# A change to a kernel

A Trainium2 kernel in raw Bass. Each change is traced through the code before it is run; then its result is given, and at the end why.

## The inputs

From the reference program:

~~~python
kernel_name = 'mk_vit_tower_d1_tok_img768_r4_e5d518'
~~~

The reference program's inputs, by name, type and shape:

~~~text
x: float32 [16, 2, 128, 128]
L0_tok_proj_w: float32 [192, 512]
L0_tok_proj_b: float32 [192]
L0_tok_pos_emb: float32 [1, 64, 192]
L0_attn_in_proj_w: float32 [768, 192]
L0_attn_conv_w: float32 [384, 1, 4]
L0_attn_conv_b: float32 [384]
L0_attn_x_proj_w: float32 [80, 384]
L0_attn_dt_proj_w: float32 [384, 48]
L0_attn_dt_proj_b: float32 [384]
L0_attn_A_log: float32 [384, 16]
L0_attn_D: float32 [384]
L0_attn_out_proj_w: float32 [192, 384]
L0_attn_alpha: float32 [384]
L0_attn_feature_gating: float32 [384]
L0_ffn_gate_w: float32 [8, 192]
L0_ffn_w1: float32 [8, 512, 192]
L0_ffn_w2: float32 [8, 192, 512]
L0_ffn_w3: float32 [8, 512, 192]
L0_ffn_ws1: float32 [512, 192]
L0_ffn_ws2: float32 [192, 512]
L0_ffn_ws3: float32 [512, 192]
~~~

## The kernel

This version passes the check below. Parts that the changes do not touch are left out, as marked.

~~~python
import numpy as np
import concourse.bass as bass
import concourse.mybir as mybir
from concourse.alu_op_type import AluOpType as ALU
from contextlib import ExitStack
F32 = mybir.dt.float32
F32R = mybir.dt.float32r
I32 = mybir.dt.int32
U32 = mybir.dt.uint32
ACT = mybir.ActivationFunctionType
AX = mybir.AxisListType
B, C_IN, IMG, PATCH = 16, 2, 128, 16
S = (IMG // PATCH) ** 2
D = 192
DA, DB = 128, D - 128
PD = C_IN * PATCH * PATCH
PK = PD // 128
T = B * S
TT = T // 128
G = 2
GT = T // G
GB = B // G
TPG = TT // G
I = 384
IC = I // 128
N = 16
R = 48
K = 4
NQ = 4
Q = N // NQ
E = 8
HID = 512
# ... lines 33 to 38 stand in the diff
def program(nc, xT_d, projT_d, projb_d, pos_d, inT_d, par_d, xpT_d, dtT_d, outT_d, gateT_d, w13T_d, w2T_d, out_d):
    ctx = ExitStack()
    with ctx:
        def sb(name, shape, dt=F32):
            return ctx.enter_context(nc.sbuf_tensor(name, shape, dt))
# ... lines 44 to 51 stand in the diff
        at = [front_at]
        def place(name, shape, dt=F32):
            size = -(-4 * int(np.prod(shape[1:])) // 32) * 32
            t = nc.alloc_sbuf_tensor_at(name, shape, dt, offset=at[0])
            at[0] += size
            return t
# ... lines 58 to 65 left out
        at[0] = front_at
# ... lines 67 to 70 left out
        at[0] = scan_at
# ... lines 72 to 75 left out
        states = place("states", [128, 3, NQ * GT])
        bc = place("bc", [128, 2, 2, NQ, GT])
        assert at[0] <= scan_at + 4 * (E + 1) * W13
        at[0] = scan_at
        w13 = place("w13", [128, E + 1, 3, 2 * HID], F32R)
# ... lines 81 to 84 left out
        gateTa = sb("gateTa", [DA, E])
        gateTb = sb("gateTb", [DB, E])
        w2_at = -(-nc.sbuf_base // 32) * 32
        w2 = sb("w2", [128, E + 1, HC * D])
        ident = sb("ident", [128, 128])
        ones = sb("ones", [128, 128])
        before = sb("before", [128, 128])
        iota_i = sb("iota_i", [128, SLOT_TILES], I32)
        iota = sb("iota", [128, SLOT_TILES])
# ... lines 94 to 100 stand in the diff
        rstd = sb("rstd", [128, TT])
        xnT = sb("xnT", [128, 2, T])
        ssm = sb("ssm", [R + 2 * N, G, GT])
        sg_at = -(-nc.sbuf_base // 32) * 32
        sg = sb("sg", [128, G, IC, GT])
        lg = sb("lg", [128, TT, E])
        sc = sb("sc", [128, TT, E])
        red = sb("red", [128, 4, TT])
# ... lines 109 to 115 stand in the diff
        rank = sb("rank", [128, TT, E])
        cnt = sb("cnt", [128, E])
        gt = sb("gt", [128, E * TT])
        ntile = sb("ntile", [128, E])
        tend = sb("tend", [128, E])
        base = sb("base", [128, E])
# ... lines 122 to 129 stand in the diff
        ysb = sb("ysb", [128, 2, D])
        at[0] = sg_at
        sa = place("sa", [128, 2, HID])
# ... lines 133 to 145 stand in the diff
        def state(r):
            return states[:, r, :]
# ... lines 148 to 151 left out
        ld_w2 = sem("ld_w2")
        raw_ld = [sem(f"raw_ld{r}") for r in range(STAGE)]
        high_ok = sem("high_ok")
        low_ok = [sem(f"low_ok{half}") for half in range(2)]
# ... lines 156 to 165 left out
        xn_tr = sem("xn_tr")
        xnT_ok = sem("xnT_ok")
# ... lines 168 to 184 left out
        u_ok = sem("u_ok")
        decay_free = sem("decay_free")
        state_free = sem("state_free")
        decay_ok = sem("decay_ok")
# ... lines 189 to 191 left out
        y_ok = sem("y_ok")
        op_mm = sem("op_mm")
# ... lines 194 to 199 stand in the diff
        mcum_ok = sem("mcum_ok")
        rank_mm = sem("rank_mm")
# ... lines 202 to 204 left out
        xs_ld = [sem(f"xs_ld{r}") for r in range(2)]
        xs_tr = sem("xs_tr")
        x_high_ok = sem("x_high_ok")
# ... lines 208 to 212 left out
        hm_tr = sem("hm_tr")
        hT_ok = sem("hT_ok")
# ... lines 215 to 236 stand in the diff
            act.wait_ge(raw_ld[v % STAGE], raw_count(v))
            act.activation(w13[:, e, 2 * half, :], raw[:, v % STAGE, :], ACT.Copy).then_inc(high_ok, 1)
        def raw_count(v):
            return 16 * sum(1 + HALVES[x][1] for x in range(v % STAGE, v + 1, STAGE))
# ... lines 241 to 246 stand in the diff
        def wait(eng, signal, count):
            if not isinstance(count, int) or count > 0:
                eng.wait_ge(signal, count)
        block = ctx.enter_context(nc.Block())
        def stage_loop(eng, parts, between=None):
            def step(s, r, ends):
# ... lines 253 to 265 stand in the diff
        def _(sp):
            xT_v = xT_d.rearrange("(k p) t -> p k t", p=128)
            sp.dma_start(xT[:, :, 0:GT], xT_v[:, :, 0:GT]).then_inc(ld_x[0], 16)
            sp.dma_start(xT[:, :, GT:T], xT_v[:, :, GT:T]).then_inc(ld_x[1], 16)
            def load_half(v):
                e, half = HALVES[v]
                old = v - STAGE
                wait(sp, low_ok[old % 2], old // 2 + 1)
                if half == 0:
                    sp.dma_start(raw[:, v % STAGE, :], w13T_d[e, 0:DA, :]).then_inc(raw_ld[v % STAGE], 16)
                else:
                    for rows in (slice(0, DB), slice(DB, 128)):
                        sp.dma_start(raw[rows, v % STAGE, :], w13T_d[e, DA:D, :]).then_inc(raw_ld[v % STAGE], 16)
# ... lines 279 to 283 left out
            for g in range(G):
                sp.wait_ge(ssm_ok, g + 1)
# ... lines 286 to 288 left out
                if g == 0:
                    sp.wait_ge(patch_mm, TT)
                    sp.wait_ge(bc_st[0], 32)
                    for r in range(2):
                        load_quad(r, r)
            for e in range(E + 1):
                sp.dma_start(w2[:, e, :].rearrange("p (c d) -> p c d", c=HC),
                             w2T_d[e].rearrange("(c p) d -> p c d", p=128)).then_inc(ld_w2, 16)
            sp.wait_ge(dt_lin, IC * G)
            for v in range(STAGE):
                load_half(v)
            sp.wait_ge(bc_st[1], 32)
            with sp.Fori(0, G * Q // 2 - 1) as zz:
                for r in range(2):
                    sp.wait_ge(cs_ok, zz * (2 * IC) + IC * (r + 1))
                    load_quad(zz * 2 + (r + 2), r)
# ... lines 305 to 332 stand in the diff
            chain(pool.tensor_scalar(veps[:, sl], mv[:, sl, 1], EPS, 1.0, ALU.add, ALU.mult))
            pool.tensor_tensor(rstd[:, sl], veps[:, sl], neghalf[:, :], ALU.pow).then_inc(rstd_ok, 1)
        def scan_inputs(pool, g):
            with pool.Fori(0, Q // 2) as jj:
                for r in range(2):
                    pool.wait_ge(bc_ld[r], 32 * (Q // 2) * g + 32 + jj * 32)
                    for i in range(IC):
                        n = r * IC + i
                        pool.wait_ge(state_free, STEPS * g + n + 1 + jj * (2 * IC))
                        pool.tensor_tensor(
                            state(n % 3).rearrange("p (n t) -> p n t", n=NQ),
                            u[:, g, i, :].unsqueeze(1).to_broadcast([128, NQ, GT]),
                            bc[:, r, 0, :, :], ALU.mult).then_inc(dbu_ok, 1)
        @block.gpsimd
        def _(pool):
            link = [0]
            def chain(ins):
                link[0] += 1
                ins.then_inc(pool_c, 1)
                pool.wait_ge(pool_c, link[0])
            chain(pool.memset(ident[:, :], 0.0))
            pool.affine_select(out=ident[:, :], in_=ident[:, :], compare_op=ALU.not_equal, fill=1.0, base=0,
                               pattern=[[-1, 128]], channel_multiplier=1).then_inc(ident_ok, 1)
            pool.memset(neghalf[:, :], -0.5).then_inc(ident_ok, 1)
            chain(pool.memset(before[:, :], 1.0))
            pool.affine_select(out=before[:, :], in_=before[:, :], compare_op=ALU.is_gt, fill=0.0, base=0,
# ... lines 359 to 369 stand in the diff
                    pool.wait_ge(dt_ok, IC * g + i + 1)
# ... lines 371 to 381 stand in the diff
                for k in range(2):
# ... lines 383 to 403 stand in the diff
            def chain(ins):
                link[0] += 1
                ins.then_inc(act_c, 1)
                act.wait_ge(act_c, link[0])
            act.dma_start(projT[:, :, :], projT_d.rearrange("(k p) d -> p k d", p=128)).then_inc(ld_proj, 16)
            act.dma_start(projb[:, :], projb_d.partition_broadcast(128)).then_inc(ld_proj, 16)
            for half in range(2):
                act.dma_start(posb[half * S:(half + 1) * S, :], pos_d).then_inc(ld_proj, 16)
            act.dma_start(inTa[:, :], inT_d[0:DA, :]).then_inc(ld_par, 16)
            act.dma_start(inTb[:, :], inT_d[DA:D, :]).then_inc(ld_par, 16)
            act.dma_start(par[:, :, :], par_d.rearrange("(i p) n -> p i n", p=128)).then_inc(ld_par, 16)
            act.dma_start(xpT[:, :, :], xpT_d.rearrange("(i p) n -> p i n", p=128)).then_inc(ld_mid, 16)
            act.dma_start(dtT[:, :], dtT_d).then_inc(ld_mid, 16)
            act.dma_start(outT[:, :, :], outT_d.rearrange("(i p) n -> p i n", p=128)).then_inc(ld_mid, 16)
# ... lines 418 to 426 stand in the diff
            act.wait_ge(pads_ok, 1)
            for g in range(G):
                transposed_to_sbuf(act, g)
                for m in range(2 * IC):
                    n = 2 * IC * g + m
                    act.wait_ge(in_mm, n + 1)
                    if m < IC:
                        act.activation(hp[:, g, m, :, K - 1:],
                                       ps[:, 4 + n % 4, :].rearrange("p (b s) -> p b s", b=GB),
                                       ACT.Copy).then_inc(hidden_ok, 1)
                    else:
                        act.activation(sg[:, g, m - IC, :], ps[:, 4 + n % 4, :], ACT.Silu).then_inc(hidden_ok, 1)
# ... lines 439 to 456 left out
            for g in range(G):
                act.wait_ge(dt_ok, IC * (g + 1))
                with act.Fori(0, Q // 2) as jj:
                    for n in range(2 * IC):
                        r, i = n // IC, n % IC
                        act.wait_ge(decay_free, STEPS * g + n + 1 + jj * (2 * IC))
                        for q in range(NQ):
                            last = act.activation(
                                decay(n % 2)[:, q, :, 1:],
# ... lines 466 to 476 stand in the diff
                    source = xnT[:, :, 128 * s:128 * (s + 1)]
                else:
                    act.wait_ge(xs_tr, s + (1 - TT))
                    source = ps[:, 4, 0:256].rearrange("p (k n) -> p k n", k=2)
                act.activation(xs_high[:, r, :, :], source, ACT.Copy).then_inc(x_high_ok, 1)
            def silu(s, r):
                act.wait_ge(up_a, s + 1)
                wait(act, hm_ok, s - 1)
                act.activation(sa[:, r, :], ps[:, r, :], ACT.Silu).then_inc(sa_ok, 1)
            def h_copy(s, r):
                act.wait_ge(hm_tr, s + 1)
# ... lines 488 to 503 stand in the diff
            def chain(ins):
                link[0] += 1
                ins.then_inc(dve_c, 1)
                dve.wait_ge(dve_c, link[0])
            def layer_norm(n):
                tiles = range(TPG * (n % G), TPG * (n % G) + TPG)
                for t in tiles:
                    last = dve.bn_stats(stats[:, t, :], h0[:, t, :])
                chain(last)
                for t in tiles:
                    last = dve.bn_aggr(mv[:, t, :], stats[:, t, :])
                last.then_inc(aggr_ok, 1)
            def normed(n):
# ... lines 517 to 523 stand in the diff
            dve.memset(hp[:, :, :, :, 0:K - 1].rearrange("p g i b s -> p (g i b) s"), 0.0).then_inc(pads_ok, 1)
            dve.wait_ge(ld_proj, 64)
            chain(dve.tensor_tensor(posb[:, :], posb[:, :], projb[:, :], ALU.add))
            for g in range(G):
                for t in range(TPG * g, TPG * (g + 1)):
                    dve.wait_ge(patch_mm, t + 1)
                    dve.tensor_tensor(h0[:, t, :], ps[:, t % 2, 0:D], posb[:, :], ALU.add).then_inc(h0_ok, 1)
                if g:
                    normed(0)
                dve.wait_ge(h0_ok, TPG * (g + 1))
# ... lines 534 to 539 left out
            def scan_coefficients(g):
                dve.wait_ge(xp_mm, g + 1)
                dve.tensor_copy(ssm[:, g, :], ps[0:R + 2 * N, 0, :]).then_inc(ssm_ok, 1)
# ... lines 543 to 561 left out
            for i in range(IC):
                dve.tensor_scalar(diagD[:, i, :], ident[:, :], par[:, i, P_D:P_D + 1], None, ALU.mult).then_inc(diag_ok, 1)
            scan_coefficients(1)
            for g in range(G):
                for i in range(IC):
# ... lines 567 to 569 left out
                    end = dt[:, g, i, S - 1::S]
                    dve.tensor_scalar(end, end, par[:, i, P_ALPHA:P_ALPHA + 1], None, ALU.mult).then_inc(dt_ok, 1)
            dve.wait_ge(expA_ok, 1)
            dve.tensor_scalar(negA[:, :, :], negA[:, :, :], -1.0, None, ALU.mult).then_inc(negA_ok, 1)
            for g in range(G):
                with dve.Fori(0, Q // 2) as jj:
                    for n in range(2 * IC):
                        r, i = n // IC, n % IC
                        s = STEPS * g + n
                        dve.wait_ge(decay_ok, s + 1 + jj * (2 * IC))
                        dve.wait_ge(dbu_ok, s + 1 + jj * (2 * IC))
                        dve.tensor_tensor_scan(state(n % 3), decays[:, n % 2, :], state(n % 3), 0.0,
                                               ALU.mult, ALU.add).then_inc(decay_free, 1)
                        dve.wait_ge(decay_free, s + 3 + jj * (2 * IC))
                        dve.tensor_tensor(state(n % 3), state(n % 3),
                                          bc[:, r, 1, :, :].rearrange("p n t -> p (n t)"),
                                          ALU.mult).then_inc(cs_ok, 1)
            dve.wait_ge(hidden_ok, 2 * IC * G)
            for g in range(G):
                dve.wait_ge(state_free, STEPS * (g + 1) + 3)
                for i in range(IC):
                    dve.tensor_tensor(sg[:, g, i, :], ps[:, YBANK[g] + i, :], sg[:, g, i, :], ALU.mult).then_inc(yevac, 1)
                dve.wait_ge(yevac, IC * (g + 1))
                for i in range(IC):
                    end = sg[:, g, i, S - 1::S]
                    dve.tensor_scalar(end, end, par[:, i, P_FG:P_FG + 1], None, ALU.mult).then_inc(y_ok, 1)
            dve.wait_ge(xn_tr, G)
            for g in range(G):
                for t in range(TPG * g, TPG * (g + 1)):
                    dve.wait_ge(op_mm, t + 1)
                    dve.tensor_tensor(h0[:, t, :], ps[:, OBANK[t % 2], 0:D], h0[:, t, :], ALU.add).then_inc(h1_ok, 1)
                if g:
# ... lines 602 to 614 stand in the diff
            def top_two():
                dve.wait_ge(lexp_ok, 1)
                chain(dve.tensor_reduce(red[:, 1, :], sc[:, :, :], AX.X, ALU.add))
                chain(dve.reciprocal(red[:, 1, :], red[:, 1, :]))
                chain(dve.tensor_tensor(sc[:, :, :], sc[:, :, :], over_e(red[:, 1, :]), ALU.mult))
                for t in range(TT):
                    last = dve.max(m8[:, t, :], sc[:, t, :])
                chain(last)
                for t in range(TT):
                    last = dve.max_index(ix[:, t, :], m8[:, t, :], sc[:, t, :])
                chain(last)
            def one_hots():
                for k in range(2):
                    last = dve.tensor_copy(ixf[:, k, :], ix[:, :, k])
                chain(last)
                for k in range(2):
                    last = dve.tensor_tensor(hot[:, k, :, :], iota[:, 0:E].unsqueeze(1).to_broadcast([128, TT, E]),
# ... lines 632 to 635 left out
                for t in range(TT):
                    ins = dve.tensor_tensor(mcum[:, t + 1, :], mcum[:, t, :], msum[:, t, :], ALU.add)
# ... lines 638 to 640 left out
                        ins.then_inc(mcum_ok, 1)
            def token_weights():
# ... lines 643 to 650 stand in the diff
                dve.tensor_copy(rank[:, :, :], ps[:, 7, RANKS:RANKS + TT * E].rearrange("p (t e) -> p t e", t=TT))
                chain(dve.tensor_copy(cnt[:, :], ps[:, 7, RANKS + TT * E:RANKS + (TT + 1) * E]))
                gt_v = gt[:, :].rearrange("p (e k) -> p e k", k=TT)
                chain(dve.tensor_tensor(gt_v, cnt[:, :].unsqueeze(2).to_broadcast([128, E, TT]),
                                        steps[:, :].unsqueeze(1).to_broadcast([128, E, TT]), ALU.is_gt))
                chain(dve.tensor_reduce(ntile[:, :], gt_v, AX.X, ALU.add))
# ... lines 657 to 663 stand in the diff
                    last = dve.tensor_tensor(hot[:, k, :, :], hot[:, k, :, :], rank[:, :, :], ALU.mult)
                chain(last)
                chain(dve.tensor_reduce(posf[:, :, :], hot[:, :, :, :], AX.X, ALU.add))
                dve.tensor_copy(pos_i[:, :, :], posf[:, :, :]).then_inc(pos_ok, 1)
# ... lines 668 to 677 stand in the diff
                    source = xnT[:, :, 128 * s:128 * (s + 1)]
                else:
                    source = ps[:, 4, 0:256].rearrange("p (k n) -> p k n", k=2)
                dve.tensor_tensor(xs_low[:, r, :, :], source, xs_high[:, r, :, :].bitcast(F32),
                                  ALU.subtract).then_inc(x_low_ok, 1)
            def gated(s, r):
                dve.wait_ge(up_c, s + 1)
                dve.wait_ge(sa_ok, s + 1)
# ... lines 686 to 714 stand in the diff
                g = n % G
# ... lines 716 to 726 stand in the diff
                if t % TPG == 0:
                    pe.wait_ge(ld_x[t // TPG], 16)
                if t >= 2:
                    pe.wait_ge(h0_ok, t - 1)
                for k in range(PK):
                    last = pe.matmul(ps[:, t % 2, 0:D], xT[:, k, 128 * t:128 * (t + 1)], projT[:, k, :],
                                     start=(k == 0), stop=(k == PK - 1))
                last.then_inc(patch_mm, 1)
            pe.wait_ge(ident_ok, 2)
            for g in range(G):
                transposes(g)
                pe.wait_ge(xnT_ok, 2 * (g + 1))
# ... lines 739 to 750 left out
            pe.wait_ge(xnT_ok, 2 * G)
            for g in range(G):
                pe.wait_ge(h_ok, g + 1)
                for i in range(IC):
                    last = pe.matmul(ps[0:R + 2 * N, 0, :], xpT[:, i, :], h[:, g, i, :], start=(i == 0), stop=(i == IC - 1))
                last.then_inc(xp_mm, 1)
# ... lines 757 to 763 left out
            for g in range(G):
# ... lines 765 to 767 left out
                with pe.Fori(0, Q // 2) as jj:
                    for n in range(2 * IC):
                        pe.wait_ge(cs_ok, STEPS * g + n + 1 + jj * (2 * IC))
                        for q in range(NQ):
                            last = pe.matmul(ps[:, YBANK[g] + n % IC, :], ident[:, :], state(n % 3)[:, q * GT:(q + 1) * GT],
                                             start=False, stop=True, skip_group_check=True)
                        last.then_inc(state_free, 1)
            for t in range(TT):
# ... lines 776 to 778 left out
                if t >= 2:
                    pe.wait_ge(h1_ok, t - 1)
                for i in range(IC):
# ... lines 782 to 796 stand in the diff
                pe.wait_ge(xs_ld[r], s * 8 + (16 - 8 * r - 8 * TT))
# ... lines 798 to 823 stand in the diff
                for c in range(HC):
# ... lines 825 to 854 stand in the diff
           L0_attn_alpha, L0_attn_feature_gating, L0_ffn_gate_w, L0_ffn_w1, L0_ffn_w2, L0_ffn_w3,
           L0_ffn_ws1, L0_ffn_ws2, L0_ffn_ws3):
    import concourse.bacc as bacc
    from concourse.bass_utils import run_bass_kernel_spmd
# ... lines 859 to 866 stand in the diff
        "projT": a(L0_tok_proj_w).T,
        "projb": a(L0_tok_proj_b),
        "pos": a(L0_tok_pos_emb)[0],
        "inT": a(L0_attn_in_proj_w).T,
        "params": np.concatenate([a(L0_attn_conv_w)[:, 0], col(L0_attn_conv_b), col(L0_attn_dt_proj_b),
                                  a(L0_attn_A_log), col(L0_attn_D), col(L0_attn_alpha),
                                  col(L0_attn_feature_gating)], axis=1),
        "xpT": a(L0_attn_x_proj_w).T,
        "dtT": a(L0_attn_dt_proj_w).T,
# ... lines 876 to 882 stand in the diff
    args = [nc.dram_tensor("in_" + n, laid[n].shape, F32, kind="ExternalInput").ap() for n in _ARRAYS]
    out = nc.dram_tensor("out", (T, D), F32, kind="ExternalOutput").ap()
    program(nc, *args, out)
    r = run_bass_kernel_spmd(nc, [{"in_" + n: v for n, v in laid.items()}], core_ids=[0])
    return r.results[0]["out"].reshape(B, S, D)
~~~

## The check

Each version is built for the chip and then run in the instruction-level simulator with its race detector on. The run must end, and the outputs must be finite and agree with the reference within bounds. A version can fail by a data race, a semaphore race, a deadlock, NaN or inf, wrong values, a read of memory that it has not written, or a refusal by the build. The simulator fills memory that was never written with NaN and refuses most reads of bytes that still belong to an earlier tile.

## Change 1, to the kernel above

~~~diff
--- before.py
+++ after.py
@@ -33,6 +33,8 @@
 HC = HID // 128
 SLOT_TILES = 2 * T // 128 + E
 TILES = TT + SLOT_TILES
+ROW = 2 * DA + 4
+FIRST_EXPERT, WEIGHT, TOKEN = 2 * DA, 2 * DA + 1, 2 * DA + 3
 EPS = 1e-5
 PARAMS = K + 1 + 1 + N + 1 + 1 + 1
 P_CW, P_CB, P_DTB, P_A, P_D, P_ALPHA, P_FG = 0, K, K + 1, K + 2, K + 2 + N, K + 3 + N, K + 4 + N
@@ -44,8 +46,8 @@
         def sem(name):
             return ctx.enter_context(nc.semaphore(name))
         bc_d = nc.dram_tensor("bc_scratch", [2, G * N, GT], F32).ap()
-        rows_d = nc.dram_tensor("rows_scratch", [TILES * 128, 2 * DA], F32).ap()
-        y_d = nc.dram_tensor("y_scratch", [TILES * 128, D], F32).ap()
+        rows_d = nc.dram_tensor("rows_scratch", [SLOT_TILES * 128, ROW], F32).ap()
+        sum_d = nc.dram_tensor("sum_scratch", [T + 128, D], F32).ap()
         STAGE = 3
         front_at = -(-nc.sbuf_base // 32) * 32
         sb("front_memory", [128, 3584])
@@ -94,7 +96,7 @@
         steps = sb("steps", [128, TT])
         neghalf = sb("neghalf", [128, TPG])
         h0 = sb("h0", [128, TT, D])
-        xn = sb("xn", [128, TT, 2 * DA])
+        xn = sb("xn", [128, TT, ROW])
         stats = sb("stats", [128, TT, 6])
         mv = sb("mv", [128, TT, 2])
         veps = sb("veps", [128, TT])
@@ -109,7 +111,6 @@
         m8 = sb("m8", [128, TT, 8])
         ix = sb("ix", [128, TT, 8], U32)
         ixf = sb("ixf", [128, 2, TT])
-        wk = sb("wk", [128, 2, TT])
         hot = sb("hot", [128, 2, TT, E])
         msum = sb("msum", [128, TT, E])
         mcum = sb("mcum", [128, TT + 1, E])
@@ -122,8 +123,14 @@
         posf = sb("posf", [128, 2, TT])
         pos_i = sb("pos_i", [128, 2, TT], I32)
         tcmp = sb("tcmp", [128, SLOT_TILES, E])
-        tef = sb("tef", [128, TILES])
-        te = sb("te", [128, TILES], I32)
+        tef = sb("tef", [128, SLOT_TILES])
+        te = sb("te", [128, SLOT_TILES], I32)
+        token_i = sb("token_i", [128, TT + 1], I32)
+        info = sb("info", [128, SLOT_TILES, ROW - 2 * DA])
+        chosen = sb("chosen", [128, 2, SLOT_TILES])
+        weight = sb("weight", [128, SLOT_TILES])
+        token = sb("token", [128, SLOT_TILES], I32)
+        token_r = sb("token_r", [128, 2], I32)
         xs = sb("xs", [128, 2, 2 * DA])
         xs_high = sb("xs_high", [128, 2, 2, 128], F32R)
         xs_low = sb("xs_low", [128, 2, 2, 128], F32R)
@@ -133,13 +140,10 @@
         hm = place("hm", [128, 2, HID])
         hT = place("hT", [128, 2, HC, 128])
         assert at[0] <= sg_at + 4 * G * IC * GT
-        at[0] = w2_at
-        yg = [place(f"yg{k}", [128, TT, D])[:, :, :] for k in range(3)]
-        assert at[0] <= w2_at + 4 * (E + 1) * HC * D
         xT = bc[:, :, :, :, :].rearrange("p a b q t -> p (a b q t)")[:, 0:PK * T].rearrange("p (k t) -> p k t", k=PK)
         hp = decays[:, :, :].rearrange("p r n -> p (r n)")[:, 0:G * IC * GB * (S + K - 1)].rearrange(
             "p (g i b s) -> p g i b s", g=G, i=IC, b=GB)
-        zeros = states[:, 0, 0:4 * 2 * DA]
+        zeros = states[:, 0, 0:4 * ROW].rearrange("p (s d) -> p s d", s=4)
         ps = ctx.enter_context(nc.psum_tensor("ps", [128, 8, 512], F32))
         def decay(r):
             return decays[:, r, :].rearrange("p (n b s) -> p n b s", n=NQ, b=GB)
@@ -194,6 +198,7 @@
         h1_ok = sem("h1_ok")
         zero_ok = sem("zero_ok")
         zero_st = sem("zero_st")
+        ids_ok = sem("ids_ok")
         lg_mm = sem("lg_mm")
         lmax_ok = sem("lmax_ok")
         lexp_ok = sem("lexp_ok")
@@ -215,22 +220,23 @@
         down_mm = sem("down_mm")
         ysb_ok = sem("ysb_ok")
         y_st = [sem(f"y_st{r}") for r in range(2)]
-        sh_ld = sem("sh_ld")
-        gat_ld = sem("gat_ld")
-        fin_ok = sem("fin_ok")
+        info_ld = sem("info_ld")
+        slots_ok = sem("slots_ok")
+        token_ok = sem("token_ok")
+        sum_st = sem("sum_st")
         out_st = sem("out_st")
         STEPS = Q * IC
         YBANK = (4, 1)
         OBANK = (0, 7)
         RANKS = 256
         rows_v = rows_d.rearrange("(s p) d -> s p d", p=128)
-        y_v = y_d.rearrange("(s p) d -> s p d", p=128)
-        out_v = out_d.rearrange("(s p) d -> s p d", p=128)
-        HALVES = [(e, half) for e in (E, *range(E)) for half in range(2)]
+        sum_v = sum_d.rearrange("(s p) d -> s p d", p=128)
+        HALVES = [(e, half) for e in range(E + 1) for half in range(2)]
         FIRST = 4
-        BEFORE_SCATTER = 10
+        FIRST_LATE = 0
+        BEFORE_SCATTER = 8
         def halves_at(s):
-            first = FIRST + 2 * (s + 1)
+            first = FIRST + 2 * (s - FIRST_LATE)
             return range(max(first, FIRST), min(first + 2, len(HALVES)))
         def high_part(act, v):
             e, half = HALVES[v]
@@ -241,6 +247,7 @@
         def low_part(eng, v):
             e, half = HALVES[v]
             eng.wait_ge(high_ok, v + 1)
+            wait(eng, low_ok[half], v // 2)
             rows = slice(DB * half, 128)
             eng.tensor_tensor(w13[rows, e, 1 + half, :], raw[rows, v % STAGE, :],
                               w13[rows, e, 2 * half, :].bitcast(F32), ALU.subtract).then_inc(low_ok[half], 1)
@@ -253,13 +260,13 @@
                 for lag, part in parts:
                     if not ends or 0 <= s + lag < TILES:
                         part(s + lag, (r + lag) % 2)
-            for s in range(-2, TT):
+            for s in range(-2, TT + 2):
                 if between:
                     between(s)
                 step(s, s % 2, True)
-            with eng.Fori(0, (TILES - TT - 2) // 2) as j:
+            with eng.Fori(0, (TILES - TT - 4) // 2) as j:
                 for r in range(2):
-                    step(j * 2 + (r + TT), r, False)
+                    step(j * 2 + (r + TT + 2), r, False)
             for s in range(TILES - 2, TILES + 1):
                 step(s, s % 2, True)
         @block.sync
@@ -305,28 +312,25 @@
             for v in range(STAGE, len(HALVES)):
                 load_half(v)
             def load_rows(n, r):
-                wait(sp, xs_tr, n - 1 - TT)
-                sp.dma_start(xs[:, r, :], rows_v[n]).then_inc(xs_ld[r], 16)
-            def store_result(n, r):
+                wait(sp, xs_tr, n - 1)
+                sp.dma_start(xs[:, r, :], rows_v[n][:, 0:2 * DA]).then_inc(xs_ld[r], 16)
+            def store_shared(n):
                 sp.wait_ge(ysb_ok, n + 1)
-                sp.dma_start(y_v[n], ysb[:, r, :]).then_inc(y_st[r], 16)
-            AHEAD = 4
-            for n in range(TT - AHEAD):
-                store_result(n, n % 2)
+                sp.dma_start(sum_v[n], ysb[:, n % 2, :]).then_inc(y_st[n % 2], 16)
+            for n in range(TT // 2):
+                store_shared(n)
             sp.wait_ge(scat_st, 16 * 2 * TT)
-            for n in range(TT, TT + 2):
-                load_rows(n, n % 2)
-                store_result(n - AHEAD, n % 2)
+            for n in range(2):
+                load_rows(n, n)
+            sp.dma_start(info[:, :, :], rows_v[:, :, 2 * DA:].rearrange("s p d -> p s d")).then_inc(info_ld, 16)
+            for n in range(TT // 2, TT):
+                store_shared(n)
             with sp.Fori(0, SLOT_TILES // 2 - 1) as j:
                 for r in range(2):
-                    load_rows(j * 2 + (r + TT + 2), r)
-                    store_result(j * 2 + (r + TT + 2 - AHEAD), r)
-            for n in range(TILES - AHEAD, TILES):
-                store_result(n, n % 2)
-            for r in range(2):
-                sp.wait_ge(y_st[r], 16 * TT // 2)
-            sp.dma_start(yg[2], y_v[0:TT].rearrange("s p d -> p s d")).then_inc(sh_ld, 16)
-            sp.wait_ge(sh_ld, 16)
+                    load_rows(j * 2 + (r + 2), r)
+            sp.wait_ge(sum_st, 16 * (1 + SLOT_TILES))
+            sp.dma_start(out_d, sum_d[0:T, :]).then_inc(out_st, 16)
+            sp.wait_ge(out_st, 16)
         def inverse_deviation(pool, chain, n):
             pool.wait_ge(aggr_ok, n + 1)
             sl = slice(TPG * (n % G), TPG * (n % G) + TPG)
@@ -359,11 +363,15 @@
                                pattern=[[1, 128]], channel_multiplier=-1).then_inc(consts_ok, 1)
             pool.memset(ones[:, :], 1.0).then_inc(consts_ok, 1)
             pool.iota(iota_i[:, :], pattern=[[1, SLOT_TILES]], base=0, channel_multiplier=0).then_inc(consts_ok, 1)
-            pool.memset(zeros[:, :], 0.0).then_inc(zero_ok, 1)
+            chain(pool.iota(token_i[:, :], pattern=[[128, TT + 1]], base=0, channel_multiplier=1))
+            pool.tensor_copy(xn[:, :, TOKEN], token_i[:, 0:TT]).then_inc(ids_ok, 1)
+            chain(pool.memset(zeros[:, :, :], 0.0))
+            pool.tensor_copy(zeros[:, :, TOKEN], token_i[:, TT:TT + 1].to_broadcast([128, 4])).then_inc(zero_ok, 1)
             pool.wait_ge(ident_ok, 2)
             for g in range(G):
                 inverse_deviation(pool, chain, g)
             pool.wait_ge(zero_st, 16 * (SLOT_TILES // 4))
+            pool.wait_ge(sum_st, 16)
             pool.sem_inc(state_free, 3)
             for g in range(G):
                 for i in range(IC):
@@ -371,11 +379,13 @@
                     pool.tensor_tensor(u[:, g, i, :], dt[:, g, i, :], h[:, g, i, :], ALU.mult).then_inc(u_ok, 1)
                 pool.wait_ge(u_ok, IC * (g + 1))
                 scan_inputs(pool, g)
-            pool.wait_ge(state_free, G * STEPS + 3)
-            low_part(pool, 0)
+            for v in range(FIRST):
+                wait(pool, low_ok[(v - 1) % 2], (v + 1) // 2)
+                low_part(pool, v)
+            pool.wait_ge(low_ok[1], FIRST // 2)
             for g in range(G):
                 inverse_deviation(pool, chain, G + g)
-            for v in range(2, BEFORE_SCATTER, 2):
+            for v in range(FIRST, BEFORE_SCATTER, 2):
                 low_part(pool, v)
             pool.wait_ge(pos_ok, 1)
             for t in range(TT):
@@ -383,21 +393,26 @@
                     pool.indirect_dma_start(
                         out=rows_d, out_offset=bass.IndirectOffsetOnAxis(ap=pos_i[:, k, t:t + 1], axis=0),
                         in_=xn[:, t, :], in_offset=None).then_inc(scat_st, 16)
-            for v in range(BEFORE_SCATTER, len(HALVES), 2):
-                low_part(pool, v)
+            def add_result(n, s, r):
+                pool.tensor_copy(token_r[:, r:r + 1], token[:, n]).then_inc(token_ok, 1)
+                pool.wait_ge(ysb_ok, s + 1)
+                pool.wait_ge(sum_st, s * 16 + 16 * (1 - TT))
+                pool.wait_ge(token_ok, s + (1 - TT))
+                pool.indirect_dma_start(
+                    out=sum_d, out_offset=bass.IndirectOffsetOnAxis(ap=token_r[:, r:r + 1], axis=0),
+                    in_=ysb[:, r, :], in_offset=None, compute_op=ALU.add).then_inc(sum_st, 16)
+            pool.wait_ge(slots_ok, 1)
             for r in range(2):
-                pool.wait_ge(y_st[r], 16 * (TILES // 2))
-            for t in range(TT):
-                for k in range(2):
-                    pool.indirect_dma_start(
-                        out=yg[k][:, t, :], out_offset=None, in_=y_d,
-                        in_offset=bass.IndirectOffsetOnAxis(ap=pos_i[:, k, t:t + 1], axis=0)).then_inc(gat_ld, 16)
+                pool.wait_ge(y_st[r], 16 * TT // 2)
+            with pool.Fori(0, SLOT_TILES // 2) as j:
+                for r in range(2):
+                    add_result(bass.ds(j * 2 + r, 1), j * 2 + (r + TT), r)
         def transposed_to_sbuf(act, n):
             g = n % G
             act.wait_ge(xn_tr, n + 1)
-            end = DB if n < G else 128
-            act.activation(xnT[:, 0, g * GT:(g + 1) * GT], ps[:, 2, :], ACT.Copy).then_inc(xnT_ok, 1)
-            act.activation(xnT[0:end, 1, g * GT:(g + 1) * GT], ps[0:end, 3, :], ACT.Copy).then_inc(xnT_ok, 1)
+            bank, end = (2, DB) if n < G else (4, 128)
+            act.activation(xnT[:, 0, g * GT:(g + 1) * GT], ps[:, bank, :], ACT.Copy).then_inc(xnT_ok, 1)
+            act.activation(xnT[0:end, 1, g * GT:(g + 1) * GT], ps[0:end, bank + 1, :], ACT.Copy).then_inc(xnT_ok, 1)
         @block.scalar
         def _(act):
             link = [0]
@@ -418,9 +433,9 @@
             act.dma_start(gateTa[:, :], gateT_d[0:DA, :]).then_inc(ld_mid, 16)
             act.dma_start(gateTb[:, :], gateT_d[DA:D, :]).then_inc(ld_mid, 16)
             act.wait_ge(zero_ok, 1)
-            for z in range(SLOT_TILES // 4):
-                act.dma_start(rows_v[TT + 4 * z:TT + 4 * z + 4].rearrange("s p d -> p s d"),
-                              zeros[:, :].rearrange("p (s d) -> p s d", s=4)).then_inc(zero_st, 16)
+            for z in range(0, SLOT_TILES, 4):
+                act.dma_start(rows_v[z:z + 4].rearrange("s p d -> p s d"), zeros[:, :, :]).then_inc(zero_st, 16)
+            act.dma_start(sum_v[TT], zeros[:, 0, 0:D]).then_inc(sum_st, 16)
             def conv_silu(g):
                 act.wait_ge(conv_ok, g + 1)
                 act.activation(h[:, g, :, :], u[:, g, :, :], ACT.Silu).then_inc(h_ok, 1)
@@ -466,11 +481,12 @@
                                 dt[:, g, i, :].rearrange("p (b s) -> p b s", b=GB)[:, :, 1:], ACT.Exp,
                                 scale=negA[:, i, :].rearrange("p (j r q) -> p j r q", r=2, q=NQ)[:, jj, r, q:q + 1])
                         last.then_inc(decay_ok, 1)
-            act.wait_ge(state_free, G * STEPS + 3)
+            act.wait_ge(u_ok, IC * G)
+            act.wait_ge(decay_ok, G * STEPS)
+            act.wait_ge(state_free, STEPS + 3 + 1)
             for v in range(FIRST):
                 high_part(act, v)
-            for g in range(G):
-                transposed_to_sbuf(act, G + g)
+            transposed_to_sbuf(act, G)
             def x_high(s, r):
                 wait(act, up_c, s - 1)
                 if isinstance(s, int) and s < TT:
@@ -488,16 +504,15 @@
                 act.activation(hT[:, r, :, :], ps[:, 5, :].rearrange("p (c n) -> p c n", c=HC),
                                ACT.Copy).then_inc(hT_ok, 1)
             def between(s):
-                if s == -1:
+                if s == FIRST_LATE:
+                    act.wait_ge(state_free, G * STEPS + 3)
+                if s == 0:
+                    transposed_to_sbuf(act, G + 1)
                     act.wait_ge(lmax_ok, 1)
                     act.activation(sc[:, :, :], lg[:, :, :], ACT.Exp).then_inc(lexp_ok, 1)
                 for v in halves_at(s):
                     high_part(act, v)
-            stage_loop(act, [(2, x_high), (1, silu), (0, h_copy)], between)
-            for t in range(TT):
-                act.wait_ge(fin_ok, t + 1)
-                act.dma_start(out_v[t], h0[:, t, :]).then_inc(out_st, 16)
-            act.wait_ge(out_st, 16 * TT)
+            stage_loop(act, [(1, silu), (2, x_high), (0, h_copy)], between)
         @block.vector
         def _(dve):
             link = [0]
@@ -517,7 +532,7 @@
                 dve.wait_ge(rstd_ok, n + 1)
                 for t in range(TPG * (n % G), TPG * (n % G) + TPG):
                     if n >= G:
-                        dve.tensor_scalar(xn[:, t, D:], h0[:, t, DA:], mv[:, t, 0:1], rstd[:, t:t + 1],
+                        dve.tensor_scalar(xn[:, t, D:2 * DA], h0[:, t, DA:], mv[:, t, 0:1], rstd[:, t:t + 1],
                                           ALU.subtract, ALU.mult)
                     dve.tensor_scalar(xn[:, t, 0:D], h0[:, t, :], mv[:, t, 0:1], rstd[:, t:t + 1],
                                       ALU.subtract, ALU.mult).then_inc(xn_ok, 1)
@@ -602,13 +617,12 @@
                     normed(G)
                 dve.wait_ge(h1_ok, TPG * (g + 1))
                 layer_norm(G + g)
-            normed(G + 1)
-            for v in range(1, FIRST, 2):
-                low_part(dve, v)
             def over_e(ap):
                 return ap.unsqueeze(2).to_broadcast([128, TT, E])
+            def second_rows():
+                normed(G + 1)
             def shifted_logits():
-                dve.wait_ge(lg_mm, 1)
+                dve.wait_ge(lg_mm, G)
                 chain(dve.tensor_copy(lg[:, :, :], ps[:, 7, 0:TT * E].rearrange("p (t e) -> p t e", t=TT)))
                 chain(dve.tensor_reduce(red[:, 0, :], lg[:, :, :], AX.X, ALU.max))
                 dve.tensor_tensor(lg[:, :, :], lg[:, :, :], over_e(red[:, 0, :]), ALU.subtract).then_inc(lmax_ok, 1)
@@ -643,8 +657,10 @@
                 chain(dve.tensor_tensor(red[:, 2, :], m8[:, :, 0], m8[:, :, 1], ALU.add))
                 chain(dve.tensor_scalar(red[:, 2, :], red[:, 2, :], 1e-20, None, ALU.add))
                 chain(dve.reciprocal(red[:, 2, :], red[:, 2, :]))
+                dve.wait_ge(ids_ok, 1)
+                dve.tensor_copy(xn[:, :, FIRST_EXPERT], ixf[:, 0, :])
                 for k in range(2):
-                    last = dve.tensor_tensor(wk[:, k, :], m8[:, :, k], red[:, 2, :], ALU.mult)
+                    last = dve.tensor_tensor(xn[:, :, WEIGHT + k], m8[:, :, k], red[:, 2, :], ALU.mult)
                 chain(last)
             def tile_counts():
                 dve.wait_ge(rank_mm, 1)
@@ -657,7 +673,7 @@
                 chain(dve.tensor_tensor_scan(tend[:, :], ones[:, 0:E], ntile[:, :], 0.0, ALU.mult, ALU.add))
                 chain(dve.tensor_tensor(base[:, :], tend[:, :], ntile[:, :], ALU.subtract))
             def slots():
-                chain(dve.tensor_scalar(base[:, :], base[:, :], float(TT), 128.0, ALU.add, ALU.mult))
+                chain(dve.tensor_scalar(base[:, :], base[:, :], 128.0, None, ALU.mult))
                 chain(dve.tensor_tensor(rank[:, :, :], rank[:, :, :],
                                         base[:, :].unsqueeze(1).to_broadcast([128, TT, E]), ALU.add))
                 for k in range(2):
@@ -668,10 +684,22 @@
             def tile_experts():
                 chain(dve.tensor_tensor(tcmp[:, :, :], iota[:, :].unsqueeze(2).to_broadcast([128, SLOT_TILES, E]),
                                         tend[:, :].unsqueeze(1).to_broadcast([128, SLOT_TILES, E]), ALU.is_ge))
-                dve.memset(tef[:, 0:TT], float(E))
-                chain(dve.tensor_reduce(tef[:, TT:], tcmp[:, :, :], AX.X, ALU.add))
-                chain(dve.tensor_scalar(tef[:, TT:], tef[:, TT:], float(E - 1), None, ALU.min))
+                chain(dve.tensor_reduce(tef[:, :], tcmp[:, :, :], AX.X, ALU.add))
+                chain(dve.tensor_scalar(tef[:, :], tef[:, :], float(E - 1), None, ALU.min))
                 dve.tensor_copy(te[:, :], tef[:, :]).then_inc(te_ok, 1)
+            def slot_weights():
+                dve.wait_ge(info_ld, 16)
+                dve.tensor_copy(token[:, :], info[:, :, TOKEN - 2 * DA])
+                for k, same in enumerate((ALU.is_equal, ALU.not_equal)):
+                    last = dve.tensor_tensor(chosen[:, k, :], info[:, :, FIRST_EXPERT - 2 * DA], tef[:, :], same)
+                chain(last)
+                for k in range(2):
+                    last = dve.tensor_tensor(chosen[:, k, :], chosen[:, k, :], info[:, :, WEIGHT + k - 2 * DA], ALU.mult)
+                chain(last)
+                dve.tensor_tensor(weight[:, :], chosen[:, 0, :], chosen[:, 1, :], ALU.add).then_inc(slots_ok, 1)
+                dve.wait_ge(slots_ok, 1)
+                for r in range(2):
+                    dve.wait_ge(y_st[r], 16 * TT // 2)
             def x_low(s, r):
                 dve.wait_ge(x_high_ok, s + 1)
                 if isinstance(s, int) and s < TT:
@@ -686,29 +714,23 @@
                 dve.tensor_tensor(hm[:, r, :], ps[:, 2 + r, :], sa[:, r, :], ALU.mult).then_inc(hm_ok, 1)
             def result(s, r):
                 dve.wait_ge(down_mm, s + 1)
-                if isinstance(s, int):
+                if isinstance(s, int) and s < TT:
                     wait(dve, y_st[r], 16 * (s // 2))
-                else:
-                    dve.wait_ge(y_st[r], s * 8 - 8 * r)
-                dve.tensor_copy(ysb[:, r, :], ps[:, 6 + r, 0:D]).then_inc(ysb_ok, 1)
+                    dve.tensor_tensor(ysb[:, r, :], ps[:, 6 + r, 0:D], h0[:, s, :], ALU.add).then_inc(ysb_ok, 1)
+                    return
+                if not isinstance(s, int) or s >= TT + 2:
+                    dve.wait_ge(sum_st, s * 16 + 16 * -TT)
+                n = slice(s - TT, s - TT + 1) if isinstance(s, int) else bass.ds(s + -TT, 1)
+                dve.tensor_tensor(ysb[:, r, :], ps[:, 6 + r, 0:D], weight[:, n].to_broadcast([128, D]),
+                                  ALU.mult).then_inc(ysb_ok, 1)
             def between(s):
-                for stage in {-2: (shifted_logits,), -1: (top_two,), 0: (one_hots,), 1: (token_weights, tile_counts),
-                              2: (slots,), 3: (tile_experts,)}.get(s, ()):
+                for stage in {-1: (second_rows,), 0: (shifted_logits, top_two), 1: (one_hots,), 2: (token_weights, tile_counts),
+                              3: (slots,), 4: (tile_experts,), TT + 1: (slot_weights,)}.get(s, ()):
                     stage()
                 for v in halves_at(s):
-                    if v % 2:
+                    if v % 2 or v >= BEFORE_SCATTER:
                         low_part(dve, v)
-            stage_loop(dve, [(2, x_low), (1, gated), (-1, result)], between)
-            dve.wait_ge(sh_ld, 16)
-            chain(dve.tensor_tensor(h0[:, :, :], h0[:, :, :], yg[2], ALU.add))
-            dve.wait_ge(gat_ld, 16 * 2 * TT)
-            for t in range(TT):
-                last = dve.scalar_tensor_tensor(h0[:, t, :], yg[0][:, t, :], wk[:, 0, t:t + 1], h0[:, t, :],
-                                                ALU.mult, ALU.add)
-            chain(last)
-            for t in range(TT):
-                dve.scalar_tensor_tensor(h0[:, t, :], yg[1][:, t, :], wk[:, 1, t:t + 1], h0[:, t, :],
-                                         ALU.mult, ALU.add).then_inc(fin_ok, 1)
+            stage_loop(dve, [(1, gated), (2, x_low), (-1, result)], between)
         @block.tensor
         def _(pe):
             def transposes(n):
@@ -716,11 +738,11 @@
                 pe.wait_ge(xn_ok, TPG * (n + 1))
                 if n:
                     pe.wait_ge(xnT_ok, 2 * n)
+                bank, end = (2, DB) if n < G else (4, 128)
                 for q in range(TPG):
                     t = TPG * g + q
-                    pe.transpose(ps[:, 2, 128 * q:128 * (q + 1)], xn[:, t, 0:DA], ident[:, :])
-                    end = DB if n < G else 128
-                    last = pe.transpose(ps[0:end, 3, 128 * q:128 * (q + 1)], xn[:, t, DA:DA + end], ident[:, :])
+                    pe.transpose(ps[:, bank, 128 * q:128 * (q + 1)], xn[:, t, 0:DA], ident[:, :])
+                    last = pe.transpose(ps[0:end, bank + 1, 128 * q:128 * (q + 1)], xn[:, t, DA:DA + end], ident[:, :])
                 last.then_inc(xn_tr, 1)
             pe.wait_ge(ld_proj, 64)
             for t in range(TT):
@@ -782,15 +804,15 @@
                     last = pe.matmul(ps[:, OBANK[t % 2], 0:D], sg[:, g, i, 128 * q:128 * (q + 1)], outT[:, i, :],
                                      start=(i == 0), stop=(i == IC - 1))
                 last.then_inc(op_mm, 1)
-            for g in range(G):
+            pe.wait_ge(h1_ok, TT)
+            def rows_and_logits(g):
                 transposes(G + g)
-            pe.wait_ge(h1_ok, TT)
-            pe.wait_ge(xnT_ok, 4 * G)
-            for t in range(TT):
-                o = ps[:, 7, t * E:(t + 1) * E]
-                pe.matmul(o, xnT[:, 0, 128 * t:128 * (t + 1)], gateTa[:, :], start=True, stop=False)
-                last = pe.matmul(o, xnT[0:DB, 1, 128 * t:128 * (t + 1)], gateTb[:, :], start=False, stop=True)
-            last.then_inc(lg_mm, 1)
+                pe.wait_ge(xnT_ok, 2 * (G + g + 1))
+                for t in range(TPG * g, TPG * (g + 1)):
+                    o = ps[:, 7, t * E:(t + 1) * E]
+                    pe.matmul(o, xnT[:, 0, 128 * t:128 * (t + 1)], gateTa[:, :], start=True, stop=False)
+                    last = pe.matmul(o, xnT[0:DB, 1, 128 * t:128 * (t + 1)], gateTb[:, :], start=False, stop=True)
+                last.then_inc(lg_mm, 1)
             def x_transposes(s, r):
                 if isinstance(s, int) and s < TT:
                     return
@@ -798,26 +820,25 @@
                 pe.wait_ge(x_low_ok, s)
                 pe.transpose(ps[:, 4, 0:128], xs[:, r, 0:DA], ident[:, :])
                 pe.transpose(ps[:, 4, 128:256], xs[:, r, DA:], ident[:, :]).then_inc(xs_tr, 1)
-            routed = [False]
-            def expert(s):
-                if not routed[0]:
-                    return E
-                return pe.value_load(te[0:1, s:s + 1] if isinstance(s, int) else te[0:1, bass.ds(s, 1)],
-                                     min_val=0, max_val=E)
+            def expert(weights, s):
+                if isinstance(s, int) and s < TT:
+                    return weights[:, 0]
+                n = slice(s - TT, s - TT + 1) if isinstance(s, int) else bass.ds(s + -TT, 1)
+                return weights[:, 1:E + 1][:, pe.value_load(te[0:1, n], min_val=0, max_val=E - 1)]
             def up(s, r):
-                e = expert(s)
+                we = expert(w13, s)
                 pe.wait_ge(x_low_ok, s + 1)
                 wait(pe, hm_ok, s - 1)
                 high, low = xs_high[:, r, :, :], xs_low[:, r, :, :]
                 for c, done in ((0, up_a), (1, up_c)):
                     o = ps[:, 2 * c + r, :]
-                    wh, wl, we = (w13[:, e, k, c * HID:(c + 1) * HID] for k in range(3))
+                    wh, wl, ends = (we[:, k, c * HID:(c + 1) * HID] for k in range(3))
                     pe.matmul(o, high[:, 0, :], wh, start=True, stop=False)
                     pe.matmul(o, high[:, 0, :], wl, start=False, stop=False)
                     pe.matmul(o, low[:, 0, :], wh, start=False, stop=False)
                     pe.matmul(o, low[:, 0, :], wl, start=False, stop=False)
-                    pe.matmul(o, high[:, 1, :], we, start=False, stop=False)
-                    pe.matmul(o, low[:, 1, :], we, start=False, stop=True).then_inc(done, 1)
+                    pe.matmul(o, high[:, 1, :], ends, start=False, stop=False)
+                    pe.matmul(o, low[:, 1, :], ends, start=False, stop=True).then_inc(done, 1)
             def h_transposes(s, r):
                 pe.wait_ge(hm_ok, s + 1)
                 wait(pe, hT_ok, s)
@@ -825,30 +846,33 @@
                     last = pe.transpose(ps[:, 5, 128 * c:128 * (c + 1)], hm[:, r, 128 * c:128 * (c + 1)], ident[:, :])
                 last.then_inc(hm_tr, 1)
             def down(s, r):
-                e = expert(s)
+                we = expert(w2, s)
                 pe.wait_ge(hT_ok, s + 1)
                 wait(pe, ysb_ok, s - 1)
                 for c in range(HC):
-                    last = pe.matmul(ps[:, 6 + r, 0:D], hT[:, r, c, :], w2[:, e, c * D:(c + 1) * D],
+                    last = pe.matmul(ps[:, 6 + r, 0:D], hT[:, r, c, :], we[:, c * D:(c + 1) * D],
                                      start=(c == 0), stop=(c == HC - 1))
                 last.then_inc(down_mm, 1)
             def between(s):
-                if s == 1:
+                if s == -2:
+                    rows_and_logits(0)
+                    pe.wait_ge(ld_w2, 16 * (E + 1))
+                    for half in range(2):
+                        pe.wait_ge(low_ok[half], 1)
+                if s == 0:
+                    rows_and_logits(1)
+                if s == 2:
                     pe.wait_ge(mcum_ok, 1)
                     pe.wait_ge(consts_ok, 3)
                     o = ps[:, 7, RANKS:RANKS + (TT + 1) * E]
                     pe.matmul(o, ones[:, :], mcum[:, :, :].rearrange("p t e -> p (t e)"), start=True, stop=True)
                     pe.matmul(o[:, 0:TT * E], before[:, :], msum[:, :, :].rearrange("p t e -> p (t e)"),
                               start=False, stop=True, skip_group_check=True).then_inc(rank_mm, 1)
-                if s == TT - 2:
+                if s == TT - 1:
                     pe.wait_ge(te_ok, 1)
                     for half in range(2):
                         pe.wait_ge(low_ok[half], E + 1)
-                    routed[0] = True
-            pe.wait_ge(ld_w2, 16 * (E + 1))
-            for half in range(2):
-                pe.wait_ge(low_ok[half], 1)
-            stage_loop(pe, [(2, x_transposes), (1, up), (0, h_transposes), (-1, down)], between)
+            stage_loop(pe, [(1, up), (2, x_transposes), (0, h_transposes), (-1, down)], between)
 _ARRAYS = ("xT", "projT", "projb", "pos", "inT", "params", "xpT", "dtT", "outT", "gateT", "w13T", "w2T")
 def kernel(x, L0_tok_proj_w, L0_tok_proj_b, L0_tok_pos_emb, L0_attn_in_proj_w, L0_attn_conv_w, L0_attn_conv_b,
            L0_attn_x_proj_w, L0_attn_dt_proj_w, L0_attn_dt_proj_b, L0_attn_A_log, L0_attn_D, L0_attn_out_proj_w,
@@ -859,8 +883,8 @@
     a = np.asarray
     col = lambda v: a(v).reshape(I, 1)
     side = IMG // PATCH
-    w1 = np.concatenate([a(L0_ffn_w1), a(L0_ffn_ws1)[None]]).transpose(0, 2, 1)
-    w3 = np.concatenate([a(L0_ffn_w3), a(L0_ffn_ws3)[None]]).transpose(0, 2, 1)
+    w1 = np.concatenate([a(L0_ffn_ws1)[None], a(L0_ffn_w1)]).transpose(0, 2, 1)
+    w3 = np.concatenate([a(L0_ffn_ws3)[None], a(L0_ffn_w3)]).transpose(0, 2, 1)
     laid = {
         "xT": (a(x).reshape(B, C_IN, side, PATCH, side, PATCH).transpose(0, 1, 2, 4, 3, 5)
                .reshape(T, PD).T),
@@ -876,7 +900,7 @@
         "outT": a(L0_attn_out_proj_w).T,
         "gateT": a(L0_ffn_gate_w).T,
         "w13T": np.concatenate([w1, w3], axis=2),
-        "w2T": np.concatenate([a(L0_ffn_w2), a(L0_ffn_ws2)[None]]).transpose(0, 2, 1),
+        "w2T": np.concatenate([a(L0_ffn_ws2)[None], a(L0_ffn_w2)]).transpose(0, 2, 1),
     }
     laid = {n: np.ascontiguousarray(v) for n, v in laid.items()}
     nc = bacc.Bacc("TRN2", target_bir_lowering=False, num_devices=1)
~~~

### Trace

1. The hunks, in order.
   - Constants: ROW = 260, with columns 256 to 259 for expert, weights and token. `rows_d` covers 24 slot tiles; `sum_d` replaces `y_d`.
   - SBUF: `xn` widens, `wk` and `yg` go, and `info`, `chosen`, `weight`, `token`, `token_i`, `token_r` arrive. `zeros` becomes [128, 4, 260].
   - Semaphores: `ids_ok`, `info_ld`, `slots_ok`, `token_ok`, `sum_st` replace `sh_ld`, `gat_ld`, `fin_ok`.
   - Weights: the shared expert becomes index 0. HALVES, FIRST_LATE, BEFORE_SCATTER and `low_part` change.
   - `stage_loop`: the unrolled part runs to s = 9.
   - SP: stores only shared tiles, loads `info`, and copies `sum_d` to `out_d`.
   - Pool: token ids, low parts 0 to 3 and then 4 and 6, scatter, accumulate loop.
   - ACT: second transposes move to banks 4 and 5; early high parts; new part order.
   - DVE: `second_rows`, `slot_weights`, new `result`; stages from `top_two` on one trip later; low parts for odd v from 5 and for every v >= 8.
   - PE: `rows_and_logits`, `expert(weights, s)`, rank matmul at s == 2.
   - Host: shared weights first.

2. Numbers: T = 1024, TT = 8, SLOT_TILES = 24, TILES = 32, HALVES has 18 entries. `zeros` takes 1040 of the 2048 floats of `states[:, 0, :]`. The printed SBUF additions come to under 1 KiB per partition, so no total is formed.

3. New columns of `xn`. TOKEN is written by Pool under `ids_ok`. FIRST_EXPERT and WEIGHT + k are written by DVE in `token_weights` after `dve.wait_ge(ids_ok, 1)`, ending in `chain(last)`. `slots` comes later on DVE and increments `pos_ok`, which Pool awaits before the scatter. Columns 0:256 come from `normed`. All 260 columns are written before the scatter reads them.

4. Padding rows. `zeros` holds 0 with TOKEN = 1024 + partition, so an unfilled slot adds to rows 1024 to 1151 of `sum_d`, which has T + 128 = 1152 rows. Pool's tensor_copy follows `chain(pool.memset(...))`, so the memset is complete first. `zero_st` reaches 16 * 6 = 96, as Pool awaits. In bounds.

5. Banks of the second transposes. `transposes(G)` writes banks 4 and 5 after `pe.wait_ge(h1_ok, TT)`, hence after the y accumulators were evacuated. `transposes(G + 1)` at s = 0 is followed by `pe.wait_ge(xnT_ok, 8)` before `h_transposes(0)` writes bank 5. ACT's two copies therefore finish first, and that closes it.

6. Bank 7. PE's rank matmul is issued at `between(2)`, and DVE copies columns 256 to 327 at its own `between(2)`. PE's `down(1)` in step 2 writes bank 7 columns 0:192. What holds `down(1)` back?
   - `up(3)` waits `x_low_ok` 4, which DVE gives in step 1.
   - `h_transposes(2)` waits `hm_ok` 3, also DVE step 1.
   - `down(1)` waits `hT_ok` 2, and `wait(pe, ysb_ok, 0)` emits nothing.

   No printed wait places `down(1)` after DVE's read. The bytes are disjoint but the bank is shared, and the Trainium skill's PSUM page says a TensorE write and a VectorE read in one bank and quadrant at once collide even on disjoint columns. By position, though, twelve matmuls of `up(3)`, four transposes and a few small DVE operations lie between, so an actual overlap is not certain. This stays a possible conflict.

7. Order of low parts. Pool: v = 0, 1, 2, 3 with waits on the previous one, then 4 and 6, then `pos_ok`. `halves_at(s)` gives 4 + 2s and 5 + 2s for s = 0 to 6, and nothing at s = -2 and -1. DVE takes 5 at s = 0, 7 at s = 1, 8 and 9 at s = 2, 10 and 11 at s = 3, 12 and 13 at s = 4, 14 and 15 at s = 5. `wait(eng, low_ok[half], v // 2)` orders increments across Pool and DVE: v = 8 needs `low_ok[0]` 4, given by Pool's v = 6. ACT does high part 6 at s = 1, so that wait is met.

8. Staging loads. `load_half(v)` waits for low part v - 3, since there are three `raw` slots. On SP, `for v in range(STAGE, len(HALVES)): load_half(v)` runs to v = 17 before the first `store_shared(0)`. So the first shared store needs low parts 12, 13 and 14 (loads 15, 16, 17); low part 14 is `low_ok[0] >= 8`.

9. Does DVE need that store before it produces those low parts? The part list is `[(1, gated), (2, x_low), (-1, result)]`. Step 1 runs `result(0)` and step 2 `result(1)`; `wait(dve, y_st[r], 16 * (s // 2))` has count 0 for both. Step 3 runs `result(2, 0)` with count 16 on `y_st[0]`. Its only increment before then is `store_shared(0)`.

   When DVE stands there it has run `between(3)`, so low parts up to 11 are done: `low_ok[0]` = 6 and `low_ok[1]` = 6. SP passes load 13 (low 10) and load 14 (low 11: `low_ok[1]` >= 6). Load 15 has old = 12 and waits `low_ok[0] >= 7`. Low part 12 belongs to DVE at `between(4)`, behind the blocked `result(2)`.

   The cycle: DVE `result(2)` waits `y_st[0]`; `y_st[0]` needs SP's store; SP's store stands behind load 15; load 15 waits for DVE's low part 12.

10. Can another engine break the cycle? In the old text even low parts from 10 on were Pool's (`for v in range(BEFORE_SCATTER, len(HALVES), 2): low_part(pool, v)`), so 12 and 14 went ahead while DVE stood at `result(2)`. Odd 13 was done on DVE at its `between(3)`. The diff removes that Pool loop, hands those parts to DVE and shifts `halves_at` one trip later. Pool now goes from the scatter to `slots_ok`, which DVE gives at s = 9, so it does not help. The SP loop and the `result` wait stand in printed lines, contiguous on their engines, so no unseen line lies between.

11. Remaining places. The accumulate loop waits `sum_st` 16 * (s - 7) before each add, serialising the read-modify-writes as the DMA page asks. `x_transposes` keeps its lag, and the te slice stays inside 24. ACT's early high parts overlay scan memory whose layout is left out, so nothing is claimed there.

12. Weighing. The cycle of step 9 depends on no timing: whatever the speeds, SP stops at load 15 and DVE at `result(2)`. The bank 7 pair in step 6 lies one trip earlier, but an actual overlap there is not certain. The forecast is that the run stops with engines waiting on each other.

Verdict before the run: it deadlocks (chance of passing: 4 in 100).

### Result

The version failed with a data race.

~~~text
RaceCondition: Single-core race (core 0)
READ(xnT) without proper synchronization with prior op WRITE(xnT) which is Activation instruction #155, but this READ is only synchronized with Activation instructions through #154.
Prior Instruction I-973 : ACT Activation wait:S[xn_tr]>=3 out=[dt.float32@xnT_set:[[2048, 128], [1, 512]]] in=[dt.float32@ps_set+2048:[[4096, 128], [1, 512]], 0, 1, 0] func=ActivationFunctionType.Copy  update:S[xnT_ok]++1
Current Instruction I-975 : ACT Activation out=[dt.float32r@xs_high_set:[[512, 128], [1, 256]]] in=[dt.float32@xnT_set:[[2048, 128], [1024, 2], [1, 128]], 0, 1, 0] func=ActivationFunctionType.Copy  update:S[x_high_ok]++1
~~~

## Trying a fix

The current instruction is x_high(0), reading xnT; the prior one is ACT's second copy in `transposed_to_sbuf(act, G)`, waiting `xn_tr` 3. The move of the G + 1 copy to s = 0 removed the wait on `xn_tr` 4 that covered this read. ACT must await `xnT_ok` 6; group 1 is covered through `lmax_ok`. Two deadlocks follow. Step 9 holds: stores 0 to 2 must precede loads 15 to 17. Also, DVE's x_low(10) needs `load_rows(2)`, which stands behind store 7, which needs result(7) behind x_low(10). That load must precede store 7. Lastly, step 6's bank 7 pair: down(1) should await `hm_ok` 4, given by gated(3) after DVE's rank reads; up(3) precedes down(1), so no cycle arises.

~~~diff
--- before.py
+++ after.py
@@ -310,6 +310,4 @@
                     sp.wait_ge(cs_ok, zz * (2 * IC) + IC * (r + 1))
                     load_quad(zz * 2 + (r + 2), r)
-            for v in range(STAGE, len(HALVES)):
-                load_half(v)
             def load_rows(n, r):
                 wait(sp, xs_tr, n - 1)
@@ -318,5 +316,9 @@
                 sp.wait_ge(ysb_ok, n + 1)
                 sp.dma_start(sum_v[n], ysb[:, n % 2, :]).then_inc(y_st[n % 2], 16)
-            for n in range(TT // 2):
+            for v in range(STAGE, len(HALVES)):
+                if v >= len(HALVES) - STAGE:
+                    store_shared(v - (len(HALVES) - STAGE))
+                load_half(v)
+            for n in range(STAGE, TT // 2):
                 store_shared(n)
             sp.wait_ge(scat_st, 16 * 2 * TT)
@@ -324,9 +326,12 @@
                 load_rows(n, n)
             sp.dma_start(info[:, :, :], rows_v[:, :, 2 * DA:].rearrange("s p d -> p s d")).then_inc(info_ld, 16)
-            for n in range(TT // 2, TT):
+            for n in range(TT // 2, TT - 1):
                 store_shared(n)
-            with sp.Fori(0, SLOT_TILES // 2 - 1) as j:
+            load_rows(2, 0)
+            store_shared(TT - 1)
+            load_rows(3, 1)
+            with sp.Fori(0, SLOT_TILES // 2 - 2) as j:
                 for r in range(2):
-                    load_rows(j * 2 + (r + 2), r)
+                    load_rows(j * 2 + (r + 4), r)
             sp.wait_ge(sum_st, 16 * (1 + SLOT_TILES))
             sp.dma_start(out_d, sum_d[0:T, :]).then_inc(out_st, 16)
@@ -488,4 +493,5 @@
                 high_part(act, v)
             transposed_to_sbuf(act, G)
+            act.wait_ge(xnT_ok, 2 * (G + 1))
             def x_high(s, r):
                 wait(act, up_c, s - 1)
@@ -850,4 +856,6 @@
                 pe.wait_ge(hT_ok, s + 1)
                 wait(pe, ysb_ok, s - 1)
+                if isinstance(s, int) and s == 1:
+                    pe.wait_ge(hm_ok, 4)
                 for c in range(HC):
                     last = pe.matmul(ps[:, 6 + r, 0:D], hT[:, r, c, :], we[:, c * D:(c + 1) * D],
~~~

`xnT_ok` 6 is reached by ACT's own two copies, so the new wait ends and orders the read. Store 0 needs only result(0), and load 15 then gets low part 12 after result(2). Store 7 follows `load_rows(2)`, and the loop still covers 24 row tiles: four peeled and ten pairs. No SBUF is added. The main risk is a later race in the unexecuted part, such as the accumulate loop or overlays on left-out lines. Chance of passing: 77 in 100.

The patched version stopped with an error in the simulator.

~~~text
RuntimeError: Attempt to update semaphore #182 sum_st in software dma but it must start at 0 and instead its value is 16
~~~

### A second try, on top of the first

The message names no race: the fault at xnT is gone, and the run reached a fault that it hid. A DMA issued by Pool updates `sum_st`, whose value must be 0 at its first such update. Its value is 16 because ACT's `act.dma_start(sum_v[TT], zeros[:, 0, 0:D])`, added by the change, already gave 16. Pool's first update is the accumulate at slot 0. The Trainium skill's DMA page also asks for 0 at first DMA use. Repair: Pool issues the zeroing store after `zero_ok`, before its present wait for 16. Every count stays: 16 * (s - 7) before an add, 16 * 25 before the output. A second semaphore would shift those counts and leave waits for 0. `scat_st` is Pool's alone; `y_st` and `info_ld` are SP's.

~~~diff
--- before.py
+++ after.py
@@ -376,4 +376,6 @@
             for g in range(G):
                 inverse_deviation(pool, chain, g)
+            pool.wait_ge(zero_ok, 1)
+            pool.dma_start(sum_v[TT], zeros[:, 0, 0:D]).then_inc(sum_st, 16)
             pool.wait_ge(zero_st, 16 * (SLOT_TILES // 4))
             pool.wait_ge(sum_st, 16)
@@ -441,5 +443,4 @@
             for z in range(0, SLOT_TILES, 4):
                 act.dma_start(rows_v[z:z + 4].rearrange("s p d -> p s d"), zeros[:, :, :]).then_inc(zero_st, 16)
-            act.dma_start(sum_v[TT], zeros[:, 0, 0:D]).then_inc(sum_st, 16)
             def conv_silu(g):
                 act.wait_ge(conv_ok, g + 1)
~~~

All updates of `sum_st` now come from Pool's DMAs, the first at value 0, and the totals stay 16 and then 400. Pool still awaits the store before `state_free` lets the scan overwrite `zeros`, and `zero_ok` comes from Pool's own copy, so no wait can hang. The remaining risk lies in the accumulate loop and the output copy, which had not run past their first add, and in the simulator's treatment of a plain and an indirect DMA on one semaphore. Chance of passing: 80 in 100.

The patched version passed the check.

The run confirms that the check accepts the whole patch, with the accumulate loop and the output copy now run; it was not run on a chip. It cures both reported faults. The first try misnamed the prior instruction: the message reads from `ps_set+2048`, which is bank 4, and carries the wait for `xn_tr` 3, so it is the first copy of the pair; the wait for 6 covers both copies. That try also asked for more than step 9's cycle needs: store 0 before load 15 and store 1 before load 17 would break it. The two SP reorderings and the `hm_ok` wait had no run that tested them alone. Given up: `x_high(0)` starting before ACT's copies finish, `down(1)` starting before `gated(3)`, and loads 15 to 17 going ahead of stores 0 to 2.

## Why change 1 failed

The rule, from the message: ACT's own order does not cover a read of bytes that an earlier ACT instruction wrote; a wait or an explicit drain must show that write complete. Before the change, PE's `pe.wait_ge(xnT_ok, 2 * n)` in group G + 1's transposes supplied it, and ACT received it by waiting for `xn_tr` 4 before `x_high(0)`. Chip harm is unclear: the Trainium skill's VectorE page measured stale same-engine reads, but for ScalarE only with an accumulator output used as the next scale.

Second rule, from the later message: a semaphore that software DMAs update must start at 0.

The trace in hindsight. Step 5 is right about banks 4 and 5, but it stopped too early. It closed the moved transposes with "ACT's two copies therefore finish first", checking only PE's reuse of banks 4 and 5. It never asked when ACT's own reader of `xnT`, `x_high(0)`, may start. Step 1 listed "new part order" and "second transposes", but no step walked ACT from `transposed_to_sbuf(act, G)` into s = -2, where `wait(act, up_c, s - 1)` is empty for s = 0.

The cycle of steps 8 to 10 recounts correctly. It was not reached, because the race came first, and the patched version no longer has its order of loads and stores.

Step 11 passed over a second cycle, the one through `load_rows(2)` and store 7. It also recounted the waits on `sum_st` without asking which engines' DMAs update that semaphore: ACT's store came first, so Pool's first add met the value 16.

Step 6 left its bank 7 conflict as possible. No run reported it, and the patched version orders `down(1)` after DVE's read.

To carry over. When a call is moved later on an engine, check which waits moved with it, and whether a later read on that same engine relied on them, even through another engine, to know its own earlier writes complete. For each new DMA semaphore, list every engine that updates it and its value at the first software DMA.
